# A change to a kernel

A Trainium2 kernel in raw Bass. Each change is traced through the code before it is run; then its result is given, and at the end why.

## The kernel

This version passes the check below. Parts that the changes do not touch are left out, as marked.

~~~python
from contextlib import ExitStack
import concourse.bass as bass
from concourse import mybir
ALU = mybir.AluOpType
ACT = mybir.ActivationFunctionType
F32 = mybir.dt.float32
BF16 = mybir.dt.bfloat16
I32 = mybir.dt.int32
AX_X = mybir.AxisListType.X
ds = bass.ds
P = 128
UNROLL = 4
COPIES = UNROLL
def build_gnn(nc, x, src, dst, edge_type, edge_weight, rel, msg_w, msg_b, upd_w, upd_b, gate_w, gate_b, out):
    N, C = x.shape
    H = C // 2
    E = src.shape[0]
    R = rel.shape[0]
    NB = -(-N // P)
    NBX = NB + 1
    LAST = N - (NB - 1) * P
    ER = max(d for d in range(1, P + 1) if E % d == 0)
    EC = E // ER
    T = -(-((E + NB * (P - 1)) // P) // (2 * UNROLL)) * 2 * UNROLL
    G = T // UNROLL
    PAIRS = G // 2
    RT = max(d for d in range(1, P + 1) if R % d == 0)
    RK = R // RT
    W0 = H + 2
    W1 = C + 2
    ROWS = -(-(N + P) // P) * P
    EPS = 1e-5
    B4 = 4
    CB = C // B4
    NCUM = NBX + 3
    ACT_FROM = NB - NB // 3 + 1
    FB = 5
    assert EC % FB == 0 and C == 2 * P
    rec_dram = nc.dram_tensor("edge_records", [E + P, 4], F32).ap()
    sum_dram = nc.dram_tensor("source_sums", [COPIES * ROWS, W0], F32).ap()
    h_dram = nc.dram_tensor("scaled_nodes", [NB * P, W1], F32).ap()
    r_dram = nc.dram_tensor("gated_relations", [R, W1], F32).ap()
    x_halves = x.rearrange("n (h c) -> (n h) c", h=2)
    with ExitStack() as ctx:
        def sb(name, shape, dt):
            return ctx.enter_context(nc.sbuf_tensor(name, shape, dt))
        def sem(name):
            return ctx.enter_context(nc.semaphore(name))
        bank = [ctx.enter_context(nc.psum_tensor(f"bank{k}", [P, 512], F32)) for k in range(8)]
        nodes = sb("nodes", [P, NBX * C], F32)
        acc0 = sb("acc0", [P, NBX * W0], F32)
        acc1 = sb("acc1", [P, NBX * W1], F32)
        records = sb("records", [P, T * 4], F32)
        tile_base = sb("tile_base", [P, T], F32)
        node_col = sb("node_col", [1, T], I32)
        acc0_col = sb("acc0_col", [1, T], I32)
        acc1_col = sb("acc1_col", [1, T], I32)
        tile_offset = sb("tile_offset", [1, T], I32)
        iota_free = sb("iota_free", [P, P], F32)
        iota_part = sb("iota_part", [P, 1], F32)
        spare = sb("spare", [P, COPIES], F32)
        ident = sb("ident", [P, P], F32)
        earlier = sb("earlier", [P, P], F32)
        later = sb("later", [P, P], F32)
        ones = sb("ones", [P, P], F32)
        ones_bf = sb("ones_bf", [P, 1], BF16)
        dst_scale = sb("dst_scale", [P, NB], F32)
        upd_t = sb("upd_t", [P, 2 * C], F32)
        both_t = sb("both_t", [P, 2 * C], F32)
        msg_bias = sb("msg_bias", [P, C], F32)
# ... lines 71 to 106 left out
        hg = [ring[:, q * UNROLL * W1:(q + 1) * UNROLL * W1] for q in range(2)]
        rg = [ring[:, (2 + q) * UNROLL * W1:(3 + q) * UNROLL * W1] for q in range(2)]
# ... lines 109 to 113 left out
        onehot = [sb(f"onehot{q}", [P, UNROLL * P], BF16) for q in range(2)]
        onehot_w = [sb(f"onehot_w{q}", [P, UNROLL * P], F32) for q in range(2)]
        local = [sb(f"local{q}", [P, UNROLL], F32) for q in range(2)]
        not_neg = sb("not_neg", [P, UNROLL], F32)
        valid = sb("valid", [P, UNROLL], F32)
        src_rel = [sb(f"src_rel{q}", [P, UNROLL], F32) for q in range(2)]
        src_key = [sb(f"src_key{q}", [P, UNROLL], F32) for q in range(2)]
        n_earlier = sb("n_earlier", [P, UNROLL], F32)
        first_rel = sb("first_rel", [P, UNROLL], F32)
        gather_idx = [sb(f"gather_idx{q}", [P, UNROLL], I32) for q in range(2)]
        type_idx = [sb(f"type_idx{q}", [P, UNROLL], I32) for q in range(2)]
        scatter_idx = [sb(f"scatter_idx{q}", [P, UNROLL], I32) for q in range(2)]
        product = [sb(f"product{q}", [P, UNROLL * W1], F32) for q in range(2)]
        assert RK <= UNROLL
        rel_sb, rel_out = product[0][:, 0:RK * C], product[1][:, 0:RK * W1]
        sums4 = [ring[:, q * COPIES * W0:(q + 1) * COPIES * W0] for q in range(2)]
        sums = sb("sums", [P, W0], F32)
        y_node = [sb(f"y_node{q}", [P, C], F32) for q in range(2)]
        deg_dst = sb("deg_dst", [P, NB], F32)
        rdeg_dst = sb("rdeg_dst", [P, NB], F32)
        root_dst = sb("root_dst", [P, NB], F32)
        under_root = [sb(f"under_root{q}", [P, 2], F32) for q in range(2)]
# ... lines 136 to 154 left out
        const_iota = sem("const_iota")
# ... lines 156 to 179 left out
        rec_in = sem("rec_in")
# ... lines 181 to 198 left out
        summed = sem("summed")
        acc0_added = sem("acc0_added")
# ... lines 201 to 213 left out
        x1_ready = sem("x1_ready")
        deg_dst_ready = sem("deg_dst_ready")
        root_dst_ready = sem("root_dst_ready")
        dst_scale_ready = sem("dst_scale_ready")
        h_built = sem("h_built")
        h_stored = [sem(f"h_stored{q}") for q in range(2)]
        acc1_zero = sem("acc1_zero")
        idx1_ready = sem("idx1_ready")
        rows_gathered = [sem(f"rows_gathered{q}") for q in range(2)]
        local1_ready = sem("local1_ready")
        onehot1_ready = sem("onehot1_ready")
        product_ready = sem("product_ready")
        summed1 = sem("summed1")
        acc1_added = sem("acc1_added")
        staged_ready = sem("staged_ready")
        turned_done = sem("turned_done")
        turned_copied = sem("turned_copied")
        linear_done = sem("linear_done")
        x_bias_ready = sem("x_bias_ready")
# ... lines 233 to 241 left out
        out_built = sem("out_built")
        out_stored = [sem(f"out_stored{q}") for q in range(2)]
        def tiles(ap, n):
            return ap.rearrange("p (s c) -> p s c", s=n)
        def columns(engine, table, i, q, most):
            _, values = nc.values_load_multi_w_load_instructions(
                table[0:1, ds(i * (2 * UNROLL) + q * UNROLL, UNROLL)], engines=(engine,), min_val=0, max_val=most,
                skip_runtime_bounds_check_because="the table holds block numbers from 0 to NB times a row's width")
            return values
        block = ctx.enter_context(nc.Block())
        @block.sync
        def _(sp):
            def as_rows(a):
                return a.rearrange("(p c) -> p c", p=ER)
            sp.dma_start(dst_i, as_rows(dst)).then_inc(dst_in, 16)
            sp.dma_start(next_dst[0:ER - 1, :], as_rows(dst)[1:ER, 0:1], allow_slow_non_contiguous=True).then_inc(dst_in, 16)
            sp.dma_start(src_i, as_rows(src)).then_inc(edges_in, 16)
            sp.dma_start(wgt_f, as_rows(edge_weight)).then_inc(edges_in, 16)
            sp.dma_start(typ_i, as_rows(edge_type)).then_inc(edges_in, 16)
            sp.dma_start(tiles(nodes[:, 0:(NB - 1) * C], NB - 1),
                         x[0:(NB - 1) * P, :].rearrange("(b p) c -> p b c", p=P)).then_inc(x_in, 16)
            sp.wait_ge(tail_zero, 1)
            sp.dma_start(nodes[0:LAST, (NB - 1) * C:NB * C], x[(NB - 1) * P:N, :]).then_inc(x_tail_in, 16)
            sp.wait_ge(acc0_zero, 1)
            for k in range(COPIES):
                sp.dma_start(sum_dram[k * ROWS:(k + 1) * ROWS, :].rearrange("(p r) c -> p (r c)", p=P),
                             acc0[:, 0:ROWS // P * W0]).then_inc(zeroed, 16)
            sp.wait_ge(tables_ready, 3)
            sp.wait_ge(rec_ready, 1)
            with sp.Fori(0, PAIRS) as i:
                for s in range(2 * UNROLL):
                    off = sp.value_load(tile_offset[0:1, ds(i * (2 * UNROLL) + s, 1)], min_val=0, max_val=E)
                    sp.dma_start(records[:, ds(i * (8 * UNROLL) + 4 * s, 4)],
                                 rec_dram[ds(off, P), :]).then_inc(rec_in, 16)
                sp.wait_ge(rec_in, i * (32 * UNROLL) + 32 * UNROLL)
                sp.sem_inc(wait_holder, 1)
            sp.wait_ge(rel_ready, 1)
            sp.dma_start(r_dram.rearrange("(k p) c -> p k c", p=RT), tiles(rel_out[0:RT, :], RK)).then_inc(rel_stored, 16)
            for s in range(UNROLL):
                sp.wait_ge(added[s], G * 16)
            sp.wait_ge(summed, G + 2)
            def load_sums(b, q):
                sp.dma_start(tiles(sums4[q], COPIES), sum_dram.rearrange("(k r) c -> r k c", k=COPIES)[ds(b * P, P)]
                             ).then_inc(sums_in[q], 16)
            def store_h(b, q, n):
                sp.wait_ge(h_built, n + 2)
                sp.dma_start(h_dram[ds(b * P, P), :], h_rows[q]).then_inc(h_stored[q], 16)
            load_sums(0, 0)
            load_sums(1, 1)
            with sp.Fori(0, (NB - 1) // 2 - 1) as i:
                for q in range(2):
                    sp.wait_ge(block_summed, i * 2 + (q + 1))
                    load_sums(i * 2 + (q + 2), q)
                    store_h(i * 2 + q, q, i * 2 + (q + 1))
            sp.wait_ge(block_summed, NB - 2)
            load_sums(NB - 1, 0)
            store_h(NB - 3, 0, NB - 2)
            store_h(NB - 2, 1, NB - 1)
            store_h(NB - 1, 0, NB)
            def store_out(b, q, n, rows=P):
                sp.wait_ge(out_built, n)
                sp.dma_start(out[ds(b * P, rows), :], y_out[q][0:rows, :]).then_inc(out_stored[q], 16)
            with sp.Fori(0, (NB - 1) // 2) as i:
                for q in range(2):
                    store_out(i * 2 + q, q, i * 2 + (q + 1))
            store_out(NB - 1, 0, NB, LAST)
            sp.wait_ge(out_stored[0], 16 * ((NB + 1) // 2))
            sp.wait_ge(out_stored[1], 16 * (NB // 2))
        @block.gpsimd
        def _(pool):
            pool.iota(iota_free[:, :], pattern=[[1, P]], base=0, channel_multiplier=0,
                      allow_small_or_imprecise_dtypes=True).then_inc(const_iota, 1)
            pool.iota(iota_part[:, :], pattern=[[1, 1]], base=0, channel_multiplier=1,
                      allow_small_or_imprecise_dtypes=True).then_inc(const_iota, 1)
            pool.iota(spare[:, :], pattern=[[ROWS, COPIES]], base=N, channel_multiplier=1,
                      allow_small_or_imprecise_dtypes=True).then_inc(const_iota, 1)
            pool.iota(limits[:, :], pattern=[[P, NBX + 1]], base=0, channel_multiplier=0,
                      allow_small_or_imprecise_dtypes=True).then_inc(const_iota, 1)
            pool.iota(iota_t, pattern=[[1, T]], base=0, channel_multiplier=0,
                      allow_small_or_imprecise_dtypes=True).then_inc(const_iota, 1)
            pool.iota(odd[:, :], pattern=[[2, NB]], base=-1, channel_multiplier=0,
                      allow_small_or_imprecise_dtypes=True).then_inc(const_iota, 1)
            pool.memset(nodes[:, (NB - 1) * C:NBX * C], 0.0).then_inc(tail_zero, 1)
            pool.memset(pad_rec[:, 0:1], float(2 * NBX * P)).then_inc(const_iota, 1)
            pool.memset(pad_rec[:, 1:4], 0.0).then_inc(const_iota, 1)
            pool.wait_ge(const_iota, 8)
            pool.dma_start(rec_dram[E:E + P, :], pad_rec[:, :]).then_inc(pad_stored, 16)
            rec_fields = rec4.rearrange("p (c f) -> p f c", f=4)
            pool.wait_ge(dst_in, 32)
            pool.tensor_copy(rec_fields[:, 0, :], dst_i).then_inc(rec_built, 1)
            pool.wait_ge(edges_in, 48)
            pool.tensor_copy(rec_fields[:, 1, :], src_i).then_inc(rec_built, 1)
            pool.tensor_copy(rec_fields[:, 2, :], wgt_f).then_inc(rec_built, 1)
            pool.tensor_copy(rec_fields[:, 3, :], typ_i).then_inc(rec_built, 1)
            pool.memset(acc0[:, :], 0.0).then_inc(acc0_zero, 1)
# ... lines 337 to 342 left out
            with pool.Else():
                pool.wait_ge(pos_ready, 1)
                with pool.Fori(0, EC // FB) as j:
                    pool.tensor_copy(fb_idx[0:ER, :], pos_i[:, ds(j * FB, FB)]).then_inc(fb_copied, 1)
                    pool.tensor_copy(fb_rec[0:ER, :], rec4[:, ds(j * (4 * FB), 4 * FB)]).then_inc(fb_copied, 1)
                    pool.wait_ge(fb_copied, j * 2 + 2)
                    pool.sem_inc(wait_holder, 1)
                    for s in range(FB):
                        pool.indirect_dma_start(rec_dram[0:E, :], bass.IndirectOffsetOnAxis(ap=fb_idx[0:ER, s:s + 1], axis=0),
                                                fb_rec[0:ER, 4 * s:4 * s + 4], None).then_inc(rec_stored, 16)
                    pool.wait_ge(rec_stored, j * (16 * FB) + 16 * FB)
                    pool.sem_inc(wait_holder, 1)
            pool.wait_ge(pad_stored, 16)
            pool.sem_inc(rec_ready, 1)
            def may_gather(n):
                pool.wait_ge(idx_ready, n)
                pool.wait_ge(summed, n)
                pool.sem_inc(wait_holder, 1)
            def gather(s, q):
                pool.indirect_dma_start(xg[q][:, s * H:(s + 1) * H], None, x_halves,
                                        bass.IndirectOffsetOnAxis(ap=gather_idx[q][:, s:s + 1], axis=0)
                                        ).then_inc(x_gathered[q], 16)
            def may_add(n):
                pool.wait_ge(scatter_idx_ready, n)
                pool.wait_ge(degree_ready, n)
                pool.wait_ge(combined_copied, n)
                pool.sem_inc(wait_holder, 1)
            def add_rows(s, q, n, first=False):
                if not first:
                    pool.wait_ge(added[s], (n - 1) * 16)
                    pool.sem_inc(wait_holder, 1)
                pool.indirect_dma_start(sum_dram, bass.IndirectOffsetOnAxis(ap=scatter_idx[q][:, s:s + 1], axis=0),
                                        combined[q][:, s * W0:(s + 1) * W0], None,
                                        compute_op=ALU.add).then_inc(added[s], 16)
            def gathers_and_adds(n, q, first=False):
                may_gather(n + 1)
                gather(0, 1 - q)
                may_add(n)
                for s in range(UNROLL):
                    if s:
                        gather(s, 1 - q)
                    add_rows(s, q, n, first)
# ... lines 385 to 387 left out
            pool.wait_ge(zeroed, 16 * COPIES)
            gathers_and_adds(1, 0, first=True)
            with pool.Fori(1, PAIRS) as i:
                gathers_and_adds(i * 2, 1)
                gathers_and_adds(i * 2 + 1, 0)
            may_add(G)
            for s in range(UNROLL):
                add_rows(s, 1, G)
            pool.wait_ge(rel_stored, 16)
            pool.wait_ge(h_stored[0], 16 * ((NB + 1) // 2))
            pool.wait_ge(h_stored[1], 16 * (NB // 2))
            with pool.Fori(0, PAIRS) as i:
                for q in range(2):
                    n = i * 2 + (q + 1)
                    pool.wait_ge(idx1_ready, n)
                    pool.wait_ge(product_ready, n)
                    pool.sem_inc(wait_holder, 1)
                    for s in range(UNROLL):
                        pool.indirect_dma_start(hg[q][:, s * W1:(s + 1) * W1], None, h_dram,
                                                bass.IndirectOffsetOnAxis(ap=gather_idx[q][:, s:s + 1], axis=0)
                                                ).then_inc(rows_gathered[q], 16)
                        pool.indirect_dma_start(rg[q][:, s * W1:(s + 1) * W1], None, r_dram,
                                                bass.IndirectOffsetOnAxis(ap=type_idx[q][:, s:s + 1], axis=0)
                                                ).then_inc(rows_gathered[q], 16)
            def add_bias(b, q, n):
                pool.wait_ge(bias_added, n)
                pool.sem_inc(wait_holder, 1)
                pool.tensor_tensor(x_bias[q], nodes[:, ds(b * C, C)], upd_bias[:, :], ALU.add).then_inc(x_bias_ready, 1)
            pool.wait_ge(product_ready, G + 2)
            with pool.Fori(0, (NB - 1) // 2) as i:
                for q in range(2):
                    add_bias(i * 2 + q, q, i * 2 + (q + 1))
            add_bias(NB - 1, 0, NB)
        @block.scalar
        def _(act):
            def blocks(w):
                return [[w[0], w[1], w[2], w[3]], [w[1], w[0], w[3], w[2]],
                        [w[2], w[3], w[0], w[1]], [w[3], w[2], w[1], w[0]]]
            for m, w in enumerate((msg_w, upd_w)):
                for o, line in enumerate(blocks(w)):
                    for c, piece in enumerate(line):
                        p0, c0 = (o % 2) * CB, (2 * m + o // 2) * C + c * CB
                        act.dma_start(w_nat[p0:p0 + CB, c0:c0 + CB], piece).then_inc(weights_in, 16)
            act.dma_start(tiles(rel_sb[0:RT, :], RK), rel.rearrange("(k p) c -> p k c", p=RT)).then_inc(weights_in, 16)
            act.dma_start(gate_wb[:, :], gate_w.broadcast_to([P, C])).then_inc(weights_in, 16)
            act.dma_start(gate_bb[:, :], gate_b.rearrange("(a b) -> a b", b=1).broadcast_to([P, 1])).then_inc(weights_in, 16)
            act.dma_start(bias_raw[:, :], upd_b.rearrange("(a b) c -> a (b c)", a=1).broadcast_to([P, C])
                          ).then_inc(weights_in, 16)
            act.dma_start(bias_col[:, :], msg_b.rearrange("(k b) c -> (b c) k", k=2), allow_slow_non_contiguous=True).then_inc(weights_in, 16)
            act.wait_ge(counted, 1)
            act.wait_ge(const_iota, 8)
            for n, b in enumerate(range(ACT_FROM, NB)):
                act.activation(junk_bf, block_bf, ACT.Sign, bias=odd[0:ER, b:b + 1], scale=-2.0,
                               accum_out=cum_act[0:ER, b:b + 1]).then_inc(counted_act, 1)
                act.wait_ge(counted_act, n + 1)
            def rec_col(i, q, f):
                return records[:, ds(i * (8 * UNROLL) + 4 * UNROLL * q, 4 * UNROLL)].rearrange(
                    "p (s f) -> p s f", f=4)[:, :, f]
            def indices(i, q, peel):
                act.wait_ge(rec_in, i * (32 * UNROLL) + 32 * UNROLL)
                if not peel:
                    act.wait_ge(x_gathered[q], i * (16 * UNROLL))
                act.activation(gather_idx[q][:, :], rec_col(i, q, 1), ACT.Copy, scale=2.0, bias=1.0).then_inc(idx_ready, 1)
            def copies(i, q, peel):
                n = i * 2 + (q + 1)
                act.wait_ge(spread_done, n)
                act.copy(spread_sb, bank[2][:, :]).then_inc(spread_copied, 1)
                act.wait_ge(combined_done, n)
                if not peel:
                    for s in range(UNROLL):
                        act.wait_ge(added[s], (n - 2) * 16)
                act.copy(tiles(combined[q], UNROLL)[:, :, 0:H], tiles(bank[3][:, :], UNROLL)).then_inc(combined_copied, 1)
            indices(0, 0, True)
            indices(0, 1, True)
            copies(0, 0, True)
            indices(1, 0, False)
            copies(0, 1, True)
            act.wait_ge(gate_lin, RK + 1)
            act.activation(gate[0:RT, :], gate_z[0:RT, :], ACT.Sigmoid, bias=gate_bb[0:RT, :]).then_inc(gate_ready, 1)
            with act.Fori(1, PAIRS - 1) as i:
                indices(i, 1, False)
# ... lines 469 to 483 left out
            for k in range(2):
                act.wait_ge(folded, 3 + k)
                act.copy(both_t[:, k * C:(k + 1) * C], bank[6 + k][:, 0:C]).then_inc(fold_ready, 1)
            act.wait_ge(folded, 5)
            act.copy(msg_bias[:, :], bank[5][:, 0:C]).then_inc(fold_ready, 1)
            act.sem_inc(h_built, 2)
            act.wait_ge(rel_stored, 16)
            act.wait_ge(deg_dst_ready, 1)
            act.activation(root_dst[:, :], deg_dst[:, :], ACT.Sqrt).then_inc(root_dst_ready, 1)
            def node_roots(q, n):
                act.wait_ge(eps_added, n)
                act.activation(roots[q][:, :], under_root[q][:, :], ACT.Sqrt).then_inc(roots_ready, 1)
            def scaled_rows(b, q, n, i):
                act.wait_ge(x1_ready, n)
                if i is not None:
                    act.wait_ge(h_stored[q], i * 16)
                act.mul(h_rows[q][:, 0:C], nodes[:, ds(b * C, C)], rroots[q][:, 0:1])
                act.copy(h_rows[q][:, C:C + 2], rroots[q][:, :]).then_inc(h_built, 1)
            node_roots(0, 1)
            node_roots(1, 2)
            scaled_rows(0, 0, 1, None)
            node_roots(0, 3)
            scaled_rows(1, 1, 2, None)
            with act.Fori(1, (NB - 1) // 2) as i:
                for q in range(2):
                    node_roots(1 - q, i * 2 + (q + 2))
                    scaled_rows(i * 2 + q, q, i * 2 + (q + 1), i)
            scaled_rows(NB - 1, 0, NB, (NB - 1) // 2)
            def indices1(i, q, peel):
                if not peel:
                    act.wait_ge(rows_gathered[q], i * (32 * UNROLL))
                act.copy(gather_idx[q][:, :], rec_col(i, q, 1))
                act.copy(type_idx[q][:, :], rec_col(i, q, 3)).then_inc(idx1_ready, 1)
            for q in range(2):
                indices1(0, q, True)
            with act.Fori(1, PAIRS) as i:
                for q in range(2):
                    indices1(i, q, False)
            def stage(b, q):
                act.copy(staged[q][:, 0:C], nodes[:, ds(b * C, C)])
                act.copy(staged[q][:, C:2 * C], acc1[:, ds(b * W1, C)]).then_inc(staged_ready, 1)
            def copy_turned(q, n):
                act.wait_ge(turned_done, n)
                act.copy(turned[q][:, :], bank[q][:, :]).then_inc(turned_copied, 1)
            def root(q, n):
                act.wait_ge(eps1_added, n)
                act.activation(roots[q][:, 1:2], under_root[q][:, 1:2], ACT.Sqrt).then_inc(std_ready, 1)
            act.wait_ge(acc1_added, UNROLL * (G + 1))
            stage(0, 0)
            stage(1, 1)
# ... lines 534 to 546 left out
        def _(dve):
            count = [0]
            def link(ins):
                count[0] += 1
                ins.then_inc(prep, 1)
                dve.wait_ge(prep, count[0])
# ... lines 553 to 556 left out
            link(dve.tensor_scalar(work_a.bitcast(I32), dst_i, P.bit_length() - 1, None, ALU.arith_shift_right))
            dve.tensor_copy(block_bf, work_a.bitcast(I32)).then_inc(counted, 1)
            link(dve.tensor_scalar(next_dst[0:ER - 1, :], next_dst[0:ER - 1, :], P.bit_length() - 1, None,
                                   ALU.arith_shift_right))
# ... lines 561 to 566 left out
            dve.tensor_tensor(cum[0:ER, NBX + 1:NBX + 2], cum[0:ER, NBX + 1:NBX + 2],
                              cum[0:ER, NBX + 2:NBX + 3], ALU.add).then_inc(disorder_counted, 1)
            link(dve.memset(cum[0:ER, NB:NB + 2], float(EC)))
            for b in range(1, ACT_FROM):
                dve.tensor_scalar(work_a.bitcast(BF16)[:, 0:EC], block_bf, float(b), 0.0, ALU.is_lt, ALU.add,
                                  accum_out=cum[0:ER, b:b + 1]).then_inc(counted, 1)
                dve.wait_ge(counted, b + 1)
                if b == 2:
                    dve.wait_ge(prep_pe, 1)
                    dve.tensor_copy(disorder[:, :], bank[4][0:1, 2:3]).then_inc(disorder_set, 1)
                    dve.wait_ge(const_iota, 8)
                    dve.tensor_scalar(ident[:, :], iota_free[:, :], iota_part[:, :], None, ALU.is_equal).then_inc(const_done, 1)
                    dve.tensor_scalar(earlier[:, :], iota_free[:, :], iota_part[:, :], None, ALU.is_lt).then_inc(const_done, 1)
                    dve.tensor_scalar(later[:, :], iota_free[:, :], iota_part[:, :], None, ALU.is_gt).then_inc(const_done, 1)
            dve.wait_ge(counted_act, NB - ACT_FROM)
            link(dve.tensor_scalar(cum[0:ER, ACT_FROM:NB], cum_act[0:ER, ACT_FROM:NB], float(EC), 0.5, ALU.add, ALU.mult))
            dve.tensor_tensor(bucket[0:ER, :], cum[0:ER, 1:NBX + 1], cum[0:ER, 0:NBX], ALU.subtract).then_inc(counted, 1)
            dve.wait_ge(prep_pe, 2)
            link(dve.tensor_copy(starts[0:NBX, 0:2], bank[4][0:NBX, 0:2]))
            link(dve.tensor_tensor(starts[0:NBX, 2:3], starts[0:NBX, 1:2], starts[0:NBX, 0:1], ALU.subtract))
# ... lines 587 to 599 left out
            dve.scalar_tensor_tensor(out=in_block, in0=iota_t[0:NBX, :], scalar=starts[0:NBX, 4:5], in1=below_next,
                                     op0=ALU.is_ge, op1=ALU.mult).then_inc(table_sel, 1)
            dve.wait_ge(prep_pe, 4)
            TH = T // 2
# ... lines 604 to 640 left out
            def field(i, q, f):
                return records[:, ds(i * (8 * UNROLL) + 4 * UNROLL * q, 4 * UNROLL)].rearrange(
                    "p (s f) -> p s f", f=4)[:, :, f]
            def bcast(ap):
                return ap.unsqueeze(2).broadcast_to([P, UNROLL, P])
            def every(ap):
                return ap.unsqueeze(1).broadcast_to([P, UNROLL, P])
# ... lines 648 to 669 left out
            def equal_sources(q, n):
                dve.wait_ge(keys_spread, n)
                dve.tensor_tensor(tiles(same, UNROLL), tiles(bank[q][:, :], UNROLL), bcast(src_key[q][:, :]),
                                  ALU.is_equal).then_inc(same_ready, 1)
# ... lines 674 to 690 left out
            def add_sums(i, q, n):
                cols = columns(mybir.EngineType.DVE, acc0_col, i, q, NB * W0)
                dve.wait_ge(summed, n + 2)
                for s in range(UNROLL):
                    here = acc0[:, ds(cols[s], H + 1)]
                    dve.wait_ge(acc0_added, n * UNROLL + s)
                    dve.tensor_tensor(here, here, bank[4 + s // 2][:, (s % 2) * C:(s % 2) * C + H + 1],
                                      ALU.add).then_inc(acc0_added, 1)
# ... lines 699 to 743 left out
            def mean_and_var(q, n, y_sem, stats_sem, var_sem, eps_sem):
                dve.bn_stats(stats[:, :], y_node[q][:, :]).then_inc(stats_sem, 1)
                dve.wait_ge(stats_sem, n)
                dve.sem_inc(wait_holder, 1)
                dve.bn_aggr(mean_var[q][:, :], stats[:, :]).then_inc(var_sem, 1)
                dve.wait_ge(var_sem, n)
                dve.tensor_scalar(under_root[q][:, 1:2], mean_var[q][:, 1:2], EPS, None, ALU.add).then_inc(eps_sem, 1)
            def residual0(b, q, n, i):
# ... lines 752 to 756 left out
                dve.scalar_tensor_tensor(out=y_node[q][:, H:C], in0=acc0[:, ds(b * W0, H)], scalar=rdeg_dst[:, ds(b, 1)],
                                         in1=nodes[:, ds(b * C + H, H)], op0=ALU.mult, op1=ALU.add).then_inc(y_ready, 1)
                dve.wait_ge(deg_src_ready, n)
                dve.reciprocal(rdeg_src[:, :], under_root[q][:, 0:1]).then_inc(rdeg_ready, 1)
                dve.wait_ge(rdeg_ready, n)
                dve.scalar_tensor_tensor(out=y_node[q][:, 0:H], in0=sums[:, 0:H], scalar=rdeg_src[:, 0:1],
                                         in1=nodes[:, ds(b * C, H)], op0=ALU.mult, op1=ALU.add).then_inc(y_ready, 1)
                dve.wait_ge(y_ready, n * 2)
                mean_and_var(q, n, y_ready, stats_ready, var_ready, eps_added)
            def normalise0(b, q, n):
                dve.wait_ge(roots_ready, n)
                dve.wait_ge(h_built, n)
                dve.reciprocal(rroots[q][:, :], roots[q][:, :]).then_inc(rroots_ready, 1)
                dve.wait_ge(rroots_ready, n)
                dve.tensor_scalar(nodes[:, ds(b * C, C)], y_node[q][:, :], mean_var[q][:, 0:1], rroots[q][:, 1:2],
                                  ALU.subtract, ALU.mult).then_inc(x1_ready, 1)
            residual0(0, 0, 1, 0)
            with dve.Fori(0, (NB - 1) // 2) as i:
# ... lines 775 to 777 left out
                normalise0(i * 2 + 1, 1, i * 2 + 2)
            normalise0(NB - 1, 0, NB)
            dve.wait_ge(acc1_zero, 1)
            def onehots(i, q):
                n = i * 2 + (q + 1)
                dve.tensor_tensor(local[q][:, :], field(i, q, 0),
                                  tile_base[:, ds(i * (2 * UNROLL) + q * UNROLL, UNROLL)],
                                  ALU.subtract).then_inc(local1_ready, 1)
                dve.wait_ge(local1_ready, n)
                dve.wait_ge(summed1, n)
                dve.tensor_tensor(tiles(onehot_w[q][:, :], UNROLL), every(iota_free[:, :]), bcast(local[q][:, :]),
                                  ALU.is_equal).then_inc(onehot1_ready, 1)
            def products(i, q):
                dve.wait_ge(rows_gathered[q], i * (32 * UNROLL) + 32 * UNROLL)
                dve.tensor_tensor(product[q][:, :], hg[q], rg[q], ALU.mult).then_inc(product_ready, 1)
            def add_sums1(i, q):
                n = i * 2 + (q + 1)
                cols = columns(mybir.EngineType.DVE, acc1_col, i, q, NB * W1)
                dve.wait_ge(summed1, n + 2)
                for s in range(UNROLL):
                    here = acc1[:, ds(cols[s], C + 1)]
                    dve.wait_ge(acc1_added, n * UNROLL + s)
                    dve.tensor_tensor(here, here, bank[4 * q + s][:, 0:C + 1], ALU.add).then_inc(acc1_added, 1)
            dve.sem_inc(product_ready, 2)
            dve.sem_inc(acc1_added, UNROLL)
            onehots(0, 0)
            onehots(0, 1)
            products(0, 0)
            products(0, 1)
            add_sums1(0, 0)
            onehots(1, 0)
            with dve.Fori(1, PAIRS - 1) as i:
                products(i, 0)
                add_sums1(i - 1, 1)
                onehots(i, 1)
                products(i, 1)
                add_sums1(i, 0)
                onehots(i + 1, 0)
            products(PAIRS - 1, 0)
            add_sums1(PAIRS - 2, 1)
            onehots(PAIRS - 1, 1)
            products(PAIRS - 1, 1)
            add_sums1(PAIRS - 1, 0)
            add_sums1(PAIRS - 1, 1)
            def residual1(b, q, n):
                dve.wait_ge(linear_done, n)
                dve.scalar_tensor_tensor(out=agg_part, in0=msg_bias[:, :], scalar=acc1[:, ds(b * W1 + C, 1)],
                                         in1=bank[4 + q][:, 0:C], op0=ALU.mult, op1=ALU.add).then_inc(agg_ready, 1)
                dve.wait_ge(agg_ready, n)
                dve.scalar_tensor_tensor(out=y_node[q][:, :], in0=agg_part, scalar=dst_scale[:, ds(b, 1)],
                                         in1=bank[2 + q][:, 0:C], op0=ALU.mult, op1=ALU.add).then_inc(linear_taken, 1)
                dve.wait_ge(linear_taken, n + 2)
                dve.wait_ge(x_bias_ready, n)
                dve.tensor_tensor(y_node[q][:, :], y_node[q][:, :], x_bias[q], ALU.add).then_inc(bias_added, 1)
                dve.wait_ge(bias_added, n + 2)
                mean_and_var(q, n, bias_added, stats1_ready, var1_ready, eps1_added)
            def normalise1(q, n, i):
                dve.wait_ge(std_ready, n)
                dve.reciprocal(rroots[q][:, 1:2], roots[q][:, 1:2]).then_inc(rstd_ready, 1)
                dve.wait_ge(rstd_ready, n)
                if i is not None:
                    dve.wait_ge(out_stored[q], i * 16)
                dve.tensor_scalar(y_out[q], y_node[q][:, :], mean_var[q][:, 0:1], rroots[q][:, 1:2],
                                  ALU.subtract, ALU.mult).then_inc(out_built, 1)
            dve.sem_inc(bias_added, 2)
            dve.sem_inc(linear_taken, 2)
# ... lines 844 to 856 left out
        def _(pe):
# ... lines 858 to 870 left out
            TH = T // 2
# ... lines 872 to 884 left out
            def spread_keys(q, n):
                pe.wait_ge(key_ready, n)
                for s in range(UNROLL):
                    mm = pe.matmul(bank[q][:, s * P:(s + 1) * P], src_key[q][:, s:s + 1].broadcast_to([P, P]),
                                   ident[:, :], start=True, stop=True)
                mm.then_inc(keys_spread, 1)
            def edges0(i, last=False):
                for q in range(2):
# ... lines 893 to 903 left out
                    for s in range(UNROLL):
                        mm = pe.matmul(bank[3][:, s * P:(s + 1) * P], spread_sb[:, s * P:(s + 1) * P],
                                       nodes[:, ds(cols[s], H)], start=True, stop=True)
                    mm.then_inc(combined_done, 1)
                    pe.wait_ge(x_gathered[q], i * (16 * UNROLL) + 16 * UNROLL)
                    pe.wait_ge(acc0_added, n * UNROLL)
                    for s in range(UNROLL):
                        c0 = (s % 2) * C
                        pe.matmul(bank[4 + s // 2][:, c0:c0 + H], onehot_w[q][:, s * P:(s + 1) * P],
                                  xg[q][:, s * H:(s + 1) * H], start=True, stop=True)
                        mm = pe.matmul(bank[4 + s // 2][:, c0 + H:c0 + H + 1], onehot[q][:, s * P:(s + 1) * P],
                                       ones_bf[:, :], start=True, stop=True)
                    mm.then_inc(summed, 1)
            spread_keys(0, 1)
            with pe.Fori(0, PAIRS - 1) as i:
                edges0(i)
            edges0(PAIRS - 1, last=True)
            pe.wait_ge(acc0_added, UNROLL * (G + 1))
            pe.wait_ge(negated, 6)
            for k in range(2):
                for o in range(2):
                    mm = pe.transpose(bank[6 + k][:, o * P:(o + 1) * P],
                                      w_nat[:, (2 + o) * C + k * P:(2 + o) * C + (k + 1) * P], ident[:, :])
                mm.then_inc(folded, 1)
            pe.wait_ge(fold_ready, 2)
            for k in range(2):
                for o in range(2):
                    mm = pe.matmul(bank[6 + k][:, 0:C], w_nat[:, o * C + k * P:o * C + (k + 1) * P],
                                   upd_t[:, o * C:(o + 1) * C], start=(o == 0), stop=(o == 1))
                mm.then_inc(folded, 1)
            for o in range(2):
                mm = pe.matmul(bank[5][:, 0:C], bias_col[:, o:o + 1].broadcast_to([P, P]),
                               upd_t[:, o * C:(o + 1) * C], start=(o == 0), stop=(o == 1))
            mm.then_inc(folded, 1)
            pe.wait_ge(fold_ready, 5)
            pe.sem_inc(summed1, 2)
            with pe.Fori(0, PAIRS) as i:
                for q in range(2):
                    n = i * 2 + (q + 1)
                    pe.wait_ge(onehot1_ready, n)
                    pe.wait_ge(product_ready, n + 2)
                    pe.wait_ge(acc1_added, n * UNROLL)
                    for s in range(UNROLL):
                        mm = pe.matmul(bank[4 * q + s][:, 0:C + 1], onehot_w[q][:, s * P:(s + 1) * P],
                                       product[q][:, s * W1:s * W1 + C + 1], start=True, stop=True)
                    mm.then_inc(summed1, 1)
            def turn(q, n):
                pe.wait_ge(staged_ready, n)
                for k in range(4):
                    mm = pe.transpose(bank[q][:, k * P:(k + 1) * P], staged[q][:, k * P:(k + 1) * P], ident[:, :])
                mm.then_inc(turned_done, 1)
            def node_products(q, n):
                pe.wait_ge(turned_copied, n)
                pe.wait_ge(linear_taken, n)
                for m, w in enumerate((upd_t, both_t)):
                    for k in range(2):
                        mm = pe.matmul(bank[2 + 2 * m + q][:, 0:C], turned[q][:, (2 * m + k) * P:(2 * m + k + 1) * P],
                                       w[:, k * C:(k + 1) * C], start=(k == 0), stop=(k == 1))
                mm.then_inc(linear_done, 1)
            pe.wait_ge(acc1_added, UNROLL * (G + 1))
            turn(0, 1)
            with pe.Fori(0, (NB - 1) // 2) as i:
# ... lines 966 to 969 left out
_INS = ['x', 'src', 'dst', 'edge_type_500', 'edge_weight', 'L1_gnn_relation_emb', 'L1_gnn_msg_w', 'L1_gnn_msg_b',
        'L1_gnn_upd_w', 'L1_gnn_upd_b', 'L1_gnn_gate_w', 'L1_gnn_gate_b']
def kernel(**inputs):
# ... lines 973 to 978 left out
    for name in _INS:
        a = _np.ascontiguousarray(inputs[name])
        arrays[f"in_{name}_dram"] = a
        args.append(nc.dram_tensor(f"in_{name}_dram", a.shape, _mybir.dt.from_np(a.dtype), kind="ExternalInput").ap())
    shape = tuple(inputs['x'].shape)
    args.append(nc.dram_tensor("out_0_dram", shape, _mybir.dt.float32, kind="ExternalOutput").ap())
# ... lines 985 to 988 left out
~~~

## The check

Each version is built for the chip and then run in the instruction-level simulator with its race detector on. The run must end, and the outputs must be finite and agree with the reference within bounds. A version can fail by a data race, a semaphore race, a deadlock, NaN or inf, wrong values, a read of memory that it has not written, or a refusal by the build. The simulator fills memory that was never written with NaN and refuses most reads of bytes that still belong to an earlier tile.

## Change 1, to the kernel above

~~~diff
--- before.py
+++ after.py
@@ -10,6 +10,7 @@
 ds = bass.ds
 P = 128
 UNROLL = 4
+BY_DMA = UNROLL - 1
 COPIES = UNROLL
 def build_gnn(nc, x, src, dst, edge_type, edge_weight, rel, msg_w, msg_b, upd_w, upd_b, gate_w, gate_b, out):
     N, C = x.shape
@@ -52,12 +53,17 @@
         acc1 = sb("acc1", [P, NBX * W1], F32)
         records = sb("records", [P, T * 4], F32)
         tile_base = sb("tile_base", [P, T], F32)
-        node_col = sb("node_col", [1, T], I32)
-        acc0_col = sb("acc0_col", [1, T], I32)
+        tables0 = sb("tables0", [P, 3 * T], I32)
+        tile_offset = tables0[0:1, 0:T]
+        node_col = tables0[0:1, T:2 * T]
+        acc0_col = tables0[0:1, 2 * T:3 * T]
         acc1_col = sb("acc1_col", [1, T], I32)
-        tile_offset = sb("tile_offset", [1, T], I32)
+        rel_rest = tables0.bitcast(F32)[0:RT, 0:RK * W1]
+        rel_part = [tables0.bitcast(BF16)[0:RT, (2 + k) * RK * W1:(3 + k) * RK * W1] for k in range(3)]
+        assert 5 * RK * W1 <= 2 * 3 * T
         iota_free = sb("iota_free", [P, P], F32)
         iota_part = sb("iota_part", [P, 1], F32)
+        iota_type = sb("iota_type", [P, RK], F32)
         spare = sb("spare", [P, COPIES], F32)
         ident = sb("ident", [P, P], F32)
         earlier = sb("earlier", [P, P], F32)
@@ -122,7 +128,10 @@
         first_rel = sb("first_rel", [P, UNROLL], F32)
         gather_idx = [sb(f"gather_idx{q}", [P, UNROLL], I32) for q in range(2)]
         type_idx = [sb(f"type_idx{q}", [P, UNROLL], I32) for q in range(2)]
+        type_col = [sb(f"type_col{q}", [P, 1], F32) for q in range(2)]
         scatter_idx = [sb(f"scatter_idx{q}", [P, UNROLL], I32) for q in range(2)]
+        type_onehot = onehot
+        type_bank = [bank[6], bank[7]]
         product = [sb(f"product{q}", [P, UNROLL * W1], F32) for q in range(2)]
         assert RK <= UNROLL
         rel_sb, rel_out = product[0][:, 0:RK * C], product[1][:, 0:RK * W1]
@@ -220,6 +229,12 @@
         acc1_zero = sem("acc1_zero")
         idx1_ready = sem("idx1_ready")
         rows_gathered = [sem(f"rows_gathered{q}") for q in range(2)]
+        rel_loaded = sem("rel_loaded")
+        rel_split = sem("rel_split")
+        type_col_ready = sem("type_col_ready")
+        types_spread = sem("types_spread")
+        type_onehot_ready = sem("type_onehot_ready")
+        rel_rows_ready = sem("rel_rows_ready")
         local1_ready = sem("local1_ready")
         onehot1_ready = sem("onehot1_ready")
         product_ready = sem("product_ready")
@@ -248,6 +263,7 @@
                 table[0:1, ds(i * (2 * UNROLL) + q * UNROLL, UNROLL)], engines=(engine,), min_val=0, max_val=most,
                 skip_runtime_bounds_check_because="the table holds block numbers from 0 to NB times a row's width")
             return values
+        GATHERED = 16 * (UNROLL + BY_DMA)
         block = ctx.enter_context(nc.Block())
         @block.sync
         def _(sp):
@@ -319,12 +335,14 @@
                       allow_small_or_imprecise_dtypes=True).then_inc(const_iota, 1)
             pool.iota(iota_t, pattern=[[1, T]], base=0, channel_multiplier=0,
                       allow_small_or_imprecise_dtypes=True).then_inc(const_iota, 1)
+            pool.iota(iota_type[:, :], pattern=[[RT, RK]], base=0, channel_multiplier=1,
+                      allow_small_or_imprecise_dtypes=True).then_inc(const_iota, 1)
             pool.iota(odd[:, :], pattern=[[2, NB]], base=-1, channel_multiplier=0,
                       allow_small_or_imprecise_dtypes=True).then_inc(const_iota, 1)
             pool.memset(nodes[:, (NB - 1) * C:NBX * C], 0.0).then_inc(tail_zero, 1)
             pool.memset(pad_rec[:, 0:1], float(2 * NBX * P)).then_inc(const_iota, 1)
             pool.memset(pad_rec[:, 1:4], 0.0).then_inc(const_iota, 1)
-            pool.wait_ge(const_iota, 8)
+            pool.wait_ge(const_iota, 9)
             pool.dma_start(rec_dram[E:E + P, :], pad_rec[:, :]).then_inc(pad_stored, 16)
             rec_fields = rec4.rearrange("p (c f) -> p f c", f=4)
             pool.wait_ge(dst_in, 32)
@@ -394,6 +412,17 @@
             for s in range(UNROLL):
                 add_rows(s, 1, G)
             pool.wait_ge(rel_stored, 16)
+            pool.wait_ge(rec_in, 16 * T)
+            pool.wait_ge(summed, G + 2)
+            pool.wait_ge(acc0_added, UNROLL * (G + 1))
+            pool.dma_start(tiles(rel_rest, RK), r_dram.rearrange("(k p) c -> p k c", p=RT)).then_inc(rel_loaded, 16)
+            pool.wait_ge(rel_loaded, 16)
+            for k in range(3):
+                pool.tensor_copy(rel_part[k], rel_rest).then_inc(rel_split, 1)
+                pool.wait_ge(rel_split, 2 * k + 1)
+                if k < 2:
+                    pool.tensor_tensor(rel_rest, rel_rest, rel_part[k], ALU.subtract).then_inc(rel_split, 1)
+                    pool.wait_ge(rel_split, 2 * k + 2)
             pool.wait_ge(h_stored[0], 16 * ((NB + 1) // 2))
             pool.wait_ge(h_stored[1], 16 * (NB // 2))
             with pool.Fori(0, PAIRS) as i:
@@ -406,9 +435,10 @@
                         pool.indirect_dma_start(hg[q][:, s * W1:(s + 1) * W1], None, h_dram,
                                                 bass.IndirectOffsetOnAxis(ap=gather_idx[q][:, s:s + 1], axis=0)
                                                 ).then_inc(rows_gathered[q], 16)
-                        pool.indirect_dma_start(rg[q][:, s * W1:(s + 1) * W1], None, r_dram,
-                                                bass.IndirectOffsetOnAxis(ap=type_idx[q][:, s:s + 1], axis=0)
-                                                ).then_inc(rows_gathered[q], 16)
+                        if s < BY_DMA:
+                            pool.indirect_dma_start(rg[q][:, s * W1:(s + 1) * W1], None, r_dram,
+                                                    bass.IndirectOffsetOnAxis(ap=type_idx[q][:, s:s + 1], axis=0)
+                                                    ).then_inc(rows_gathered[q], 16)
             def add_bias(b, q, n):
                 pool.wait_ge(bias_added, n)
                 pool.sem_inc(wait_holder, 1)
@@ -435,7 +465,7 @@
                           ).then_inc(weights_in, 16)
             act.dma_start(bias_col[:, :], msg_b.rearrange("(k b) c -> (b c) k", k=2), allow_slow_non_contiguous=True).then_inc(weights_in, 16)
             act.wait_ge(counted, 1)
-            act.wait_ge(const_iota, 8)
+            act.wait_ge(const_iota, 9)
             for n, b in enumerate(range(ACT_FROM, NB)):
                 act.activation(junk_bf, block_bf, ACT.Sign, bias=odd[0:ER, b:b + 1], scale=-2.0,
                                accum_out=cum_act[0:ER, b:b + 1]).then_inc(counted_act, 1)
@@ -511,7 +541,10 @@
             scaled_rows(NB - 1, 0, NB, (NB - 1) // 2)
             def indices1(i, q, peel):
                 if not peel:
-                    act.wait_ge(rows_gathered[q], i * (32 * UNROLL))
+                    act.wait_ge(types_spread, i * 2 + (q - 1))
+                act.copy(type_col[q][:, :], rec_col(i, q, 3)[:, BY_DMA:UNROLL]).then_inc(type_col_ready, 1)
+                if not peel:
+                    act.wait_ge(rows_gathered[q], i * GATHERED)
                 act.copy(gather_idx[q][:, :], rec_col(i, q, 1))
                 act.copy(type_idx[q][:, :], rec_col(i, q, 3)).then_inc(idx1_ready, 1)
             for q in range(2):
@@ -574,7 +607,7 @@
                 if b == 2:
                     dve.wait_ge(prep_pe, 1)
                     dve.tensor_copy(disorder[:, :], bank[4][0:1, 2:3]).then_inc(disorder_set, 1)
-                    dve.wait_ge(const_iota, 8)
+                    dve.wait_ge(const_iota, 9)
                     dve.tensor_scalar(ident[:, :], iota_free[:, :], iota_part[:, :], None, ALU.is_equal).then_inc(const_done, 1)
                     dve.tensor_scalar(earlier[:, :], iota_free[:, :], iota_part[:, :], None, ALU.is_lt).then_inc(const_done, 1)
                     dve.tensor_scalar(later[:, :], iota_free[:, :], iota_part[:, :], None, ALU.is_gt).then_inc(const_done, 1)
@@ -784,41 +817,48 @@
                                   tile_base[:, ds(i * (2 * UNROLL) + q * UNROLL, UNROLL)],
                                   ALU.subtract).then_inc(local1_ready, 1)
                 dve.wait_ge(local1_ready, n)
-                dve.wait_ge(summed1, n)
+                dve.wait_ge(summed1, n * UNROLL)
                 dve.tensor_tensor(tiles(onehot_w[q][:, :], UNROLL), every(iota_free[:, :]), bcast(local[q][:, :]),
                                   ALU.is_equal).then_inc(onehot1_ready, 1)
+            def type_onehots(q, n):
+                dve.wait_ge(types_spread, n)
+                dve.tensor_tensor(tiles(type_onehot[q][0:RT, :], RK),
+                                  type_bank[q][0:RT, 3 * P:4 * P].unsqueeze(1).broadcast_to([RT, RK, P]),
+                                  iota_type[0:RT, :].unsqueeze(2).broadcast_to([RT, RK, P]),
+                                  ALU.is_equal).then_inc(type_onehot_ready, 1)
             def products(i, q):
-                dve.wait_ge(rows_gathered[q], i * (32 * UNROLL) + 32 * UNROLL)
-                dve.tensor_tensor(product[q][:, :], hg[q], rg[q], ALU.mult).then_inc(product_ready, 1)
+                dve.wait_ge(rows_gathered[q], i * GATHERED + GATHERED)
+                dve.wait_ge(summed1, (i * 2 + (q + 1)) * UNROLL)
+                dve.tensor_tensor(product[q][:, 0:BY_DMA * W1], hg[q][:, 0:BY_DMA * W1], rg[q][:, 0:BY_DMA * W1], ALU.mult)
+                dve.wait_ge(rel_rows_ready, i * 2 + (q + 1))
+                dve.tensor_tensor(product[q][:, BY_DMA * W1:BY_DMA * W1 + C + 1], hg[q][:, BY_DMA * W1:BY_DMA * W1 + C + 1],
+                                  type_bank[q][:, 0:C + 1], ALU.mult).then_inc(product_ready, 1)
             def add_sums1(i, q):
                 n = i * 2 + (q + 1)
                 cols = columns(mybir.EngineType.DVE, acc1_col, i, q, NB * W1)
-                dve.wait_ge(summed1, n + 2)
                 for s in range(UNROLL):
                     here = acc1[:, ds(cols[s], C + 1)]
+                    dve.wait_ge(summed1, n * UNROLL + UNROLL + s + 1)
                     dve.wait_ge(acc1_added, n * UNROLL + s)
-                    dve.tensor_tensor(here, here, bank[4 * q + s][:, 0:C + 1], ALU.add).then_inc(acc1_added, 1)
+                    dve.tensor_tensor(here, here, bank[s][:, 0:C + 1], ALU.add).then_inc(acc1_added, 1)
             dve.sem_inc(product_ready, 2)
             dve.sem_inc(acc1_added, UNROLL)
+            type_onehots(0, 1)
+            type_onehots(1, 2)
             onehots(0, 0)
-            onehots(0, 1)
-            products(0, 0)
-            products(0, 1)
-            add_sums1(0, 0)
-            onehots(1, 0)
-            with dve.Fori(1, PAIRS - 1) as i:
-                products(i, 0)
-                add_sums1(i - 1, 1)
-                onehots(i, 1)
-                products(i, 1)
-                add_sums1(i, 0)
-                onehots(i + 1, 0)
-            products(PAIRS - 1, 0)
-            add_sums1(PAIRS - 2, 1)
-            onehots(PAIRS - 1, 1)
-            products(PAIRS - 1, 1)
-            add_sums1(PAIRS - 1, 0)
-            add_sums1(PAIRS - 1, 1)
+            def edges1(i, last=False):
+                for q in range(2):
+                    products(i, q)
+                    if not last:
+                        type_onehots(q, i * 2 + (q + 3))
+                    if q == 0:
+                        onehots(i, 1)
+                    elif not last:
+                        onehots(i + 1, 0)
+                    add_sums1(i, q)
+            with dve.Fori(0, PAIRS - 1) as i:
+                edges1(i)
+            edges1(PAIRS - 1, last=True)
             def residual1(b, q, n):
                 dve.wait_ge(linear_done, n)
                 dve.scalar_tensor_tensor(out=agg_part, in0=msg_bias[:, :], scalar=acc1[:, ds(b * W1 + C, 1)],
@@ -936,17 +976,40 @@
                                upd_t[:, o * C:(o + 1) * C], start=(o == 0), stop=(o == 1))
             mm.then_inc(folded, 1)
             pe.wait_ge(fold_ready, 5)
-            pe.sem_inc(summed1, 2)
-            with pe.Fori(0, PAIRS) as i:
+            pe.sem_inc(summed1, 2 * UNROLL)
+            def spread_types(q, n):
+                pe.wait_ge(type_col_ready, n)
+                pe.matmul(type_bank[q][:, 3 * P:4 * P], type_col[q][:, :].broadcast_to([P, P]), ident[:, :], start=True,
+                          stop=True).then_inc(types_spread, 1)
+            def relation_rows(q, n):
+                pe.wait_ge(type_onehot_ready, n)
+                for part in range(3):
+                    for k in range(RK):
+                        mm = pe.matmul(type_bank[q][:, 0:C + 1], type_onehot[q][0:RT, k * P:(k + 1) * P],
+                                       rel_part[part][:, k * W1:k * W1 + C + 1], start=(part == 0 and k == 0),
+                                       stop=(part == 2 and k == RK - 1))
+                mm.then_inc(rel_rows_ready, 1)
+            def edges1(i, last=False):
                 for q in range(2):
                     n = i * 2 + (q + 1)
+                    if not last:
+                        spread_types(q, n + 2)
                     pe.wait_ge(onehot1_ready, n)
                     pe.wait_ge(product_ready, n + 2)
-                    pe.wait_ge(acc1_added, n * UNROLL)
                     for s in range(UNROLL):
-                        mm = pe.matmul(bank[4 * q + s][:, 0:C + 1], onehot_w[q][:, s * P:(s + 1) * P],
-                                       product[q][:, s * W1:s * W1 + C + 1], start=True, stop=True)
-                    mm.then_inc(summed1, 1)
+                        pe.wait_ge(acc1_added, (n - 1) * UNROLL + (s + 1))
+                        pe.matmul(bank[s][:, 0:C + 1], onehot_w[q][:, s * P:(s + 1) * P],
+                                  product[q][:, s * W1:s * W1 + C + 1], start=True, stop=True).then_inc(summed1, 1)
+                    if not last:
+                        relation_rows(q, n + 2)
+            spread_types(0, 1)
+            spread_types(1, 2)
+            pe.wait_ge(rel_split, 5)
+            relation_rows(0, 1)
+            relation_rows(1, 2)
+            with pe.Fori(0, PAIRS - 1) as i:
+                edges1(i)
+            edges1(PAIRS - 1, last=True)
             def turn(q, n):
                 pe.wait_ge(staged_ready, n)
                 for k in range(4):
~~~

### Trace

1. Diff in order.
 - `BY_DMA = 3`.
 - `tables0` [P, 3T] I32 replaces three [1, T] tables. `rel_rest` (F32) and `rel_part` (BF16) lie over it, with an assert on T.
 - `iota_type`, `type_col`, `type_onehot = onehot` and `type_bank = [bank[6], bank[7]]` are new.
 - There are six new semaphores and `GATHERED`.
 - Pool: one more iota, `const_iota` 8 to 9, a load and three-way split of the relations, three type gathers per group instead of four.
 - Act: `indices1` writes `type_col`.
 - DVE: `type_onehots`, split `products`, per-bank `add_sums1`, new loop order.
 - PE: `spread_types`, `relation_rows`, sums in `bank[s]` for both q.

2. `const_iota`: seven iotas and two memsets give 9. The three printed waits on 8 became 9, so the count agrees.

3. Layout: R is 500 by the input name, so RT = 125, RK = 4, W1 = 258 and RK*W1 = 1032. `rel_rest` covers bytes 0 to 4128. `rel_part[0]` starts at bf16 element 2064, byte 4128; the parts end at byte 10320. No overlap. The assert needs T >= 860; E is not printed, so it cannot be evaluated. A [1, T] tensor already reserves its bytes on every partition, so growth is only the small new tiles.

4. Can the rel load overwrite live tables? SP reads `tile_offset` before its last record DMAs, and Pool waits `rec_in` 16*T, the full total. PE reads `node_col` ahead of its last sums, covered by `summed` G+2. DVE reads `acc0_col`, covered by `acc0_added` 4(G+1), including the initial 4 implied by `n * UNROLL + s`. Printed readers are all covered; parts of edges0 are left out.

5. Split: the load waits `rel_stored` 16 and is itself awaited. Pool then makes copy 1, subtract 2, copy 3, subtract 4, copy 5, each waited for. PE waits `rel_split` 5. Three bf16 parts cover fp32's 24 bits, and each one-hot row selects one relation, so the sum reproduces the row. `iota_type[p,k] = p + 125k` matches row `(k p)`.

6. Operands: `spread_types` yields out[m, n] = type of edge n, as `spread_keys` does. `relation_rows` has bf16 on both sides, K = 125, N = 257. The output fits columns 0..256; types use 384..511. `type_onehots` has one PSUM and one SBUF input; the output is [125, 4, 128]. The second product likewise has one PSUM input. All legal. Slot 3 of `rg` is neither gathered nor read. Column 257 of product slot 3 is not written, and PE reads only 257 columns of each slot.

7. Gather counts: 4 + 3 DMAs give 112 = `GATHERED`, and the next group for q needs the earlier product. `type_col[q]` for trip i is rewritten after `types_spread` 2i+q-1, exactly the spread that read it: trip 1, q=0 waits 1; trip 1, q=1 waits 2.

8. `summed1` starts at 8. `add_sums1` n=1, s=0 waits 9, its own matmul. PE n=1 waits `acc1_added` 1..4, met by the initial 4; n=2, s=0 waits 5, the read of bank 0 by group 1. `onehots` for n waits 4n = 8 + 4(n-2), the last PE use of that buffer. `products` uses the same bound for `product[q]`. A middle n=20 gives 80 on both sides. The last group G expects up to 8+4G, which PE supplies.

9. Deadlock? PE trip n=1 needs `type_col_ready` 3: Act passes `types_spread` 1 and copies before its gather wait. DVE product 1 needs `rel_rows_ready` 1, supplied in the prologue. `type_onehots(0,3)` needs spread 3, which PE issues before waiting for the product. PE's `relation_rows(0,3)` then proceeds. Spread 4 needs Act past `rows_gathered[0]` 112, supplied by Pool. In the final trip neither side issues n+2. The cycle closes without blocking.

10. `onehot[q]` reuse: layer-0 reads precede `types_spread` on PE; later `type_onehots(q, n+2)` follows `products` n, which waited `rel_rows_ready` n. Closed. `relation_rows(q, n+2)` overwrites columns 0..256 only after `type_onehot_ready` n+2, which DVE issues after products n. Closed.

11. Does `spread_types(q, n+2)` get ordered with the product read of the same bank? PE code: `if not last: spread_types(q, n + 2)` stands before `pe.wait_ge(product_ready, n + 2)`. Its only wait is `type_col_ready` n+2. DVE group n reads `type_bank[q][:, 0:C + 1]` after `rel_rows_ready` n. For n=1: PE issues spread 3 into bank 6 columns 384..511 right after the prologue rows; Act's copy for it waits only on `types_spread` 1. DVE's read of bank 6 columns 0..256 waits on `rows_gathered[0]` 112 and `rel_rows_ready` 1. Neither waits for the other.

12. Could another path order them? For n=2, spread 4 follows `product_ready` 3 (product 1), and Act's `type_col` 4 follows the gathers for group 1 only. Product 2 still carries no edge to spread 4. In a middle trip n=20, spread 22 has passed product 19 by PE order, while product 20 is open. DVE waits for spread 22 only in `type_onehots`, after product 20. Both directions stay open, in every trip except the last.

13. Does the column split save it? The Trainium skill's PSUM page states that engines touching one bank and quadrant at once collide even at disjoint columns, with wrong reads as the result. Both accesses span all 128 partitions of bank 6 or 7, so quadrants coincide. Printed layer-0 code holds PE off banks 4 and 5 until `acc0_added` covers all reads. The new `bank[s]` waits are also per bank. The missing edge is specific to `type_bank`.

14. Timing in a steady trip: spread n+2 comes after the four sums of n-1 and twelve bf16 matmuls; product n comes after one-hots and four adds. These are of similar length when gathers are not the limit, so overlap is possible; slow gathers would separate them.

15. Weighing: counts, aliasing, numerics and progress close. One unordered pair remains on every trip but the last: PE's spread into bank 6 or 7 against DVE's product read of that bank. It has no ordering edge on any schedule, so a detector working by bank should report it. The doubt is whether columns rather than banks are compared. The forecast is a PSUM bank conflict.

Verdict before the run: it fails with a data race (chance of passing: 36 in 100).

### Result

The version failed with a data race.

~~~text
PsumBankConflict: PSUM bank conflict (core 0): DVE READ(bank6) and the earlier PE WRITE(bank6) both use PSUM bank 6, partitions 0-31, and nothing orders them: the earlier instruction is PE instruction #4447 and engine DVE is only synchronized with PE instructions through #4434.
Prior Instruction I-2775 :  PE Matmult wait:S[type_col_ready]>=R[PE_tmp_2772] out=[dt.float32@bank6_set+384:[[512, 128], [1, 128]]] in=[dt.float32@ident_set:[[128, 128], [1, 128]], dt.float32@type_col0_set:[[1, 128], [0, 128]]] start_tensor_calc=True stop_tensor_calc=True tile_size=(128, 128) tile_position=(0, 0)  update:S[types_spread]++1
Current Instruction I-2055 : DVE TensorTensor wait:S[rel_rows_ready]>=R[DVE_tmp_2048] out=[dt.float32@product0_set+774:[[1032, 128], [1, 257]]] in=[dt.float32@ring_set+774:[[4128, 128], [1, 257]], dt.float32@bank6_set:[[512, 128], [1, 257]]] op=AluOpType.mult  update:S[product_ready]++1
~~~

## Trying a fix

Steps 11 to 13 found this: PE #4447 is `spread_types` writing bank6+384, unordered with the DVE product reading bank6, since DVE is synchronized only through #4434. The spread needs the product's completion first; moving it below the existing `product_ready` wait supplies that for both banks.

~~~diff
--- before.py
+++ after.py
@@ -993,8 +993,8 @@
                 for q in range(2):
                     n = i * 2 + (q + 1)
+                    pe.wait_ge(onehot1_ready, n)
+                    pe.wait_ge(product_ready, n + 2)
                     if not last:
                         spread_types(q, n + 2)
-                    pe.wait_ge(onehot1_ready, n)
-                    pe.wait_ge(product_ready, n + 2)
                     for s in range(UNROLL):
                         pe.wait_ge(acc1_added, (n - 1) * UNROLL + (s + 1))
~~~

`product_ready` starts at 2, so the wait for n+2 counts product n, the last reader of that bank before the spread. The new risk is a cycle: DVE waits for spread n+2 only after product n, and Act's `type_col` n+2 needs only spread n and gathers through group n-1, all already supplied. No count changes. What remains is a fault hidden behind the first conflict, perhaps in left-out lines. Chance of passing: 87 in 100.

The patched version passed the check.

The run confirms the cause and the forecast; the patched version was not run on a chip. The patch cures the fault: every looped spread, in either bank, now follows the product that reads its bank. It gives up issuing `spread_types(q, n + 2)` before product n is done; sharing a bank forbids only the overlap of the two. To allow that overlap, the types would need a PSUM bank apart from the rows. The run settles neither design's speed.

## Why change 1 failed

The deciding rule is from the Trainium skill's PSUM page: bank and 32-partition quadrant count, not address, when two engines access PSUM.

Before the change the products read no PSUM: `rg` came by gathers into SBUF. The only matmuls in that loop wrote `bank[4 * q + s]`, and `pe.wait_ge(acc1_added, n * UNROLL)` held them until the adds had read those banks.

A chip would be harmed whenever the two accesses overlap: that page measured a matmul write against a VectorE read at disjoint columns as `PSUM_COLLISION`, with wrong data read.

The trace in hindsight. The forecast of the trace was right. Step 11 decided it by placing the spread ahead of the product wait; step 12 showed no other edge, and step 13 that separate columns do not help.

Recounted, these hold: nine `const_iota` increments, 10320 bytes, 112 per gather group, 8 + 4(n-2) = 4n.

Step 3 took R from an input name and could not evaluate T; the build got past that assert. Step 4 rested partly on left-out edges0 lines. Step 14's "similar length" is a guess.

The result settles step 15's doubt: banks, not columns, are compared. The patched version, which moves only the spread below two waits, passed, and so supports steps 5 to 10 as far as this check goes.

To carry over. When a prefetching matmul is placed ahead of the wait that follows another engine's read, check by PSUM bank and quadrant whether it writes the bank that read still uses; separate columns do not keep them apart.
